# A change to a kernel

A Trainium2 kernel in raw Bass. Each change is traced through the code before it is run; then its result is given, and at the end why.

## The inputs

From the reference program:

~~~python
kernel_name = 'mk_prb_d2_jaxref_r8_e03c52'
~~~

The reference program's inputs, by name, type and shape:

~~~text
L0_attn_x: float32 [8, 512, 128]
L0_attn_W_q: float32 [128, 128]
L0_attn_W_dkv: float32 [128, 32]
L0_attn_W_uk: float32 [32, 128]
L0_attn_W_uv: float32 [32, 128]
L0_attn_W_o: float32 [128, 128]
L0_attn_ln_gamma: float32 [32]
L0_attn_ln_beta: float32 [32]
L0_ffn_Wg: float32 [128, 8]
L0_ffn_bg: float32 [8]
L0_ffn_W1: float32 [8, 128, 512]
L0_ffn_b1: float32 [8, 512]
L0_ffn_W2: float32 [8, 512, 128]
L0_ffn_b2: float32 [8, 128]
L1_attn_cons_vec: float32 [16]
L1_attn_Wq: float32 [128, 128]
L1_attn_bq: float32 [128]
L1_attn_Wk: float32 [128, 128]
L1_attn_bk: float32 [128]
L1_attn_Wv: float32 [128, 128]
L1_attn_bv: float32 [128]
L1_attn_cg_W: float32 [128, 16]
L1_attn_cg_b: float32 [16]
L1_attn_am_W: float32 [16, 16]
L1_attn_am_b: float32 [16]
L1_attn_ca_Win: float32 [128, 384]
L1_attn_ca_bin: float32 [384]
L1_attn_ca_Wout: float32 [128, 128]
L1_attn_ca_bout: float32 [128]
L1_attn_mc_Win: float32 [128, 384]
L1_attn_mc_bin: float32 [384]
L1_attn_mc_Wout: float32 [128, 128]
L1_attn_mc_bout: float32 [128]
L1_attn_Wo: float32 [128, 128]
L1_attn_bo: float32 [128]
L1_ffn_w1_w: float32 [512, 128]
L1_ffn_w1_s: float32 [512]
L1_ffn_w2_w: float32 [512, 128]
L1_ffn_w2_s: float32 [512]
L1_ffn_h1_w: float32 [512, 512]
L1_ffn_h1_s: float32 [512]
L1_ffn_h2_w: float32 [512, 512]
L1_ffn_h2_s: float32 [512]
L1_ffn_w3_w: float32 [128, 512]
L1_ffn_w3_s: float32 [128]
~~~

## The kernel

This version passes the check below. Parts that the changes do not touch are left out, as marked.

~~~python
from contextlib import ExitStack
from dataclasses import dataclass
import numpy as np
import concourse.bass as bass
from concourse import mybir
P = 128
F32 = mybir.dt.float32
F16 = mybir.dt.float16
BF16 = mybir.dt.bfloat16
ACT = mybir.ActivationFunctionType
ALU = mybir.AluOpType
AX = mybir.AxisListType
B, T, D = 8, 512, 128
NC = T // P
NH, HD = 16, 8
NG, GH = 4, 4
MH, MD = 4, 32
E, HC = 8, 4
LAT = 32
EPS = 1e-5
CAUSAL_W = 0.7
META_W = (0.9 - 0.8) / 0.2 * 0.3
WIDE = [("l0_q", 128), ("l0_qr", 128), ("l0_o", 128), ("l1_q", 128), ("l1_k", 128), ("l1_v", 128),
        ("cg", 128), ("l1_o", 128), ("ca_q", 128), ("ca_k", 128), ("ca_v", 128), ("ca_o", 128),
        ("mc_q", 128), ("mc_k", 128), ("mc_v", 128), ("mc_o", 128), ("dkv", LAT), ("gate", E)]
COLS = [("bq", 1), ("bk", 1), ("ca_bq", 1), ("ca_bk", 1), ("mc_bq", 1), ("mc_bk", 1),
# ... lines 27 to 33 left out
    at, out = 0, {}
# ... lines 35 to 38 left out
def constants():
    ident = np.eye(P, dtype=np.float32)
    q, k = np.arange(P)[:, None], np.arange(P)[None, :]
    mask = np.where(k > q, np.float32(-1e30), np.float32(0))
# ... lines 43 to 48 left out
    cos_rows = np.tile(np.concatenate([cos, cos]), (NH, 1))
    sin_rows = np.tile(np.concatenate([-sin, sin]), (NH, 1))
# ... lines 51 to 59 stand in the diff
    b: int
    gr: int
    start: int
# ... lines 63 to 101 stand in the diff
AT.update({("fb", o): 134 + 2 * o for o in range(HC)})
AT.update({("glu", o): 135 + 2 * o for o in range(HC)})
AT.update({("glu_low", o): 136 + 2 * o for o in range(HC)})
for n_, at_ in ((1, 143), (2, 157)):
    AT.update({(f"g{n_}", o): at_ + 2 * o for o in range(HC)})
# ... lines 107 to 126 stand in the diff
XNS = numbered(["x_norm", "x1_norm"])
XLS = numbered(["xl0", "xl1"])
OCS = numbered(["ca_mul", "mc_mul"])
ROPES = numbered(["q0_sum", "k0_sum"])
def build(nc, x_in, wide_in, lat_in, cols_in, rows_in, const_in, split_in, am_in, cons_in, b2_in, out):
    WIDE_AT, n_wide = places(WIDE)
    COLS_AT, n_cols = places(COLS)
    ROWS_AT, n_rows = places(ROWS)
# ... lines 135 to 165 stand in the diff
    for g in GROUPS:
        totals[g.n % 2] += 16 if g.main >= 0 else 16 * MH
        QMAX[g.n] = totals[g.n % 2]
    SENT, LOWS, sent, lows = {}, {}, [0, 0], [0, 0]
    for at, name, w, b, n in sorted((time(at, b), name, w, b, n) for at, name, w, n in SPLITS for b in range(B)):
# ... lines 171 to 175 left out
    ctx = ExitStack()
    with ctx:
        def sb(name, shape, dt=F32):
            return ctx.enter_context(nc.sbuf_tensor(name, shape, dt))
        wide = sb("wide", [P, n_wide])
        latw = sb("latw", [LAT, 3 * 128])
        cols = sb("cols", [P, n_cols])
        rows = sb("rows", [P, n_rows])
# ... lines 184 to 190 stand in the diff
        neghalf = sb("neghalf", [P, NC])
        mod_bias = sb("mod_bias", [P, 1])
        half_s1 = sb("half_s1", [P, HC])
        s12 = sb("s12", [P, HC])
        ca_bo7 = sb("ca_bo7", [P, 1])
        mc_bo15 = sb("mc_bo15", [P, 1])
        def W(name):
            a, b = WIDE_AT[name]
            return wide[:, a:b]
        def V(name, i=0, n=P):
            a, _ = COLS_AT[name]
            return cols[0:n, a + i:a + i + 1]
# ... lines 203 to 205 left out
        def C(name):
            a, b = CONST_AT[name]
            return const[:, a:b]
# ... lines 209 to 213 left out
        xT = sb("xT", [P, T])
        xT1 = sb("xT1", [P, T])
# ... lines 216 to 218 left out
        mv = sb("mv", [P, NC, 2])
        ve = sb("ve", [P, NC])
        rstd = sb("rstd", [P, NC])
        latn = sb("latn", [P, NC, LAT])
        latT = sb("latT", [LAT, T])
        r_a = sb("r_a", [P, T])
        r_b = sb("r_b", [P, T])
# ... lines 226 to 233 left out
        vc = sb("vc", [P, NC, D])
        negmax = sb("negmax", [P, 2, NC, GH], F16)
        mrow = sb("mrow", [GH, 2, T], F16)
        probs = sb("probs", [P, 2, GH, T])
        osb = sb("osb", [P, 2, T])
        rden = sb("rden", [P, NC, NH])
        onorm = sb("onorm", [P, NC, NH, HD])
        oT = sb("oT", [P, T])
# ... lines 242 to 248 stand in the diff
        h32 = sb("h32", [P, HC, T])
        hm = sb("hm", [P, 2, T])
        lg = sb("lg", [P, NC, E])
# ... lines 252 to 254 left out
        gates = sb("gates", [P, NC, E])
        cmp1 = r_a[:, 0:NC * E * E].rearrange("p (c e f) -> p c e f", e=E, f=E)
        cmp2 = r_b[:, 0:NC * E * E].rearrange("p (c e f) -> p c e f", e=E, f=E)
        am, cons = r_a[0:16, 128:256], r_a[0:16, 256:257]
# ... lines 259 to 261 left out
        psum = ctx.enter_context(nc.psum_tensor("banks", [P, 8, 512], F32))
        SCO, TRA, OUT, M, U, N = 0, 2, 4, 5, 6, 7
        SCALE = {True: float(HD) ** -0.5, False: float(MD) ** -0.5}
        sems = {}
        def sem(name):
            if name not in sems:
                sems[name] = ctx.enter_context(nc.semaphore(name))
            return sems[name]
        stage = probs[:, :, :, :].rearrange("p a g t -> p a (g t)")
        late = h32[:, :, :].rearrange("p h t -> p (h t)")
# ... lines 272 to 284 stand in the diff
            n = 3 * len(parts)
            j = 0
            for (a_hi, a_lo, b_hi, b_lo) in parts:
                for a, b in ((a_hi, b_hi), (a_hi, b_lo), (a_lo, b_hi)):
                    last = mm(bank, cols_, a, b, j == 0, j == n - 1)
                    j += 1
            return last
        def ch(c):
            return slice(c * P, (c + 1) * P)
# ... lines 294 to 297 left out
        def taken(engine, bank, name, b):
            engine.wait_ge(sem(f"{bank}_taken"), BANK[bank][name, b] + 1)
        def full(engine, bank, name, b):
            engine.wait_ge(sem(f"{bank}_full"), FULL[bank][name, b] + 1)
# ... lines 302 to 309 stand in the diff
                    c, pair = j // 2, j % 2
                    kw, _ = width(g, c)
                    if j == 0:
                        if main(g):
                            pe.wait_ge(sem(f"kq{g.gr}"), 32 * (g.main // NG + 1))
# ... lines 315 to 325 left out
                def max_rows(g):
                    pe.wait_ge(sem("max"), 16 * (g.n + 1))
                    own("m", "mrow", g.n)
                    for c in range(NC):
                        last = mm(M, ch(c), negmax[:, g.n % 2, c, :], ident16[:, :], True, True, rows_=slice(0, GH))
                    last.then_inc(sem("m_full"), 1)
                def trans(g, j):
                    c, pair = j // 2, j % 2
                    _, q0 = width(g, c)
                    if j == 0:
                        pe.wait_ge(sem(f"qmax{g.n % 2}"), QMAX[g.n])
                    for s in range(2):
                        h, tile = 2 * pair + s, 2 * (8 * g.n + j) + s
                        if tile >= 2:
                            pe.wait_ge(sem("exp"), tile - 1)
                        if main(g):
                            lhsT, rhs = kp[32 * h:32 * h + 32, g.gr, ch(c)], qs[32 * h:32 * h + 32, g.gr, q0:T]
                        else:
                            lhsT, rhs = kc[0:97, h, ch(c)], qc[0:97, h, q0:T]
                        mm(TRA + s, slice(q0, T), lhsT, rhs, True, True).then_inc(sem("trans"), 1)
# ... lines 346 to 349 left out
                        pe.wait_ge(sem("exp"), GH * (NC * g.n + c + 1))
# ... lines 351 to 373 left out
                        last = nc.tensor.transpose(psum[:, bank, ch(c)], xn[:, c, :], C("ident"))
# ... lines 375 to 381 left out
                def opening(G):
                    if (b := due(G, "xT0")) is not None:
                        pe.wait_ge(sem("xn"), XNS["x_norm", b] + 1)
                        own("u", "xT0", b)
                        transpose_x(U).then_inc(sem("u_full"), 1)
# ... lines 387 to 408 stand in the diff
                            own("n", name, b)
                            project(N, latw[:, 128 * k:128 * k + 128], latT[:, :]).then_inc(sem("n_full"), 1)
                    if (b := due(G, "v0a")) is not None:
                        own("m", "v0a", b)
                        for c in range(NC):
                            last = mm(M, slice(P * c, P * c + 96), latT[:, ch(c)], latw[:, 256:352], True, True)
                        last.then_inc(sem("m_full"), 1)
                    if (b := due(G, "v0b")) is not None:
                        own("m", "v0b", b)
# ... lines 418 to 423 stand in the diff
                    if i == 0:
                        pe.wait_ge(sem("xl"), XLS["xl0", b] + 1)
                    own("u", ("up", i), b)
                    three(U, slice(0, T), [(part(w_hi, "W1", i, P), part(w_lo, "W1", i, P), xh[:, 0, :], xl[:, 0, :])]) \
                        .then_inc(sem("u_full"), 1)
                def down(b, e, c):
                    if b == 0 and e == 0 and c == 0:
                        pe.wait_ge(sem("w_lo"), 4)
# ... lines 432 to 448 left out
                def heads(G):
# ... lines 450 to 456 left out
                                    last = nc.tensor.transpose(psum[:, M, ch(c)], osb[:, g.main % 2, ch(c)], C("ident"))
                                last.then_inc(sem("m_full"), 1)
                    for L in range(2):
                        if (b := due(G, f"back{L}")) is not None:
                            taken(pe, "m", (f"h{L}", NG - 1), b)
                            own("m", f"back{L}", b)
                            for c in range(NC):
                                last = nc.tensor.transpose(psum[:, M, ch(c)], onorm[:, c, :, :].rearrange("p h d -> p (h d)"),
# ... lines 465 to 482 stand in the diff
                        own("n", "xT1", b)
                        transpose_x(N).then_inc(sem("n_full"), 1)
# ... lines 485 to 497 left out
                        pe.wait_ge(sem("w_lo"), NW)
# ... lines 499 to 502 left out
                        .then_inc(sem("u_full"), 1)
# ... lines 504 to 513 left out
                        last.then_inc(sem("u_full"), 1)
# ... lines 515 to 534 left out
                                last.then_inc(sem("m_full"), 1)
                def mixing(G):
# ... lines 537 to 540 left out
                            project(M, W(f"{name}_o"), oc[:, :]).then_inc(sem("m_full"), 1)
                    for name, w in (("mcq", "mc_q"), ("mck", "mc_k")):
                        if (b := due(G, name)) is not None:
                            taken(pe, "m", "back1", b)
                            own("m", name, b)
                            project(M, W(w), ctxT[:, :]).then_inc(sem("m_full"), 1)
                    if (b := due(G, "mcv")) is not None:
                        own("m", "mcv", b)
                        values(M, ctxT, W("mc_v")).then_inc(sem("m_full"), 1)
                    if (b := due(G, "wo1")) is not None:
# ... lines 551 to 569 stand in the diff
                    between(G)
# ... lines 571 to 573 left out
            def _(dve):
# ... lines 575 to 595 left out
                def max_out(g):
                    full(dve, "m", "mrow", g.n)
                    if g.n >= 2:
                        dve.wait_ge(sem(f"qmax{g.n % 2}"), QMAX[g.n - 2])
                    v.tensor_copy(mrow[:, g.n % 2, :], psum[0:GH, M, :]).then_inc(sem("m_taken"), 1)
                def norm_stats(src):
                    for c in range(NC):
                        ins = v.bn_stats(stats[:, c, :], src(c))
                    link(ins)
                    for c in range(NC):
                        ins = v.bn_aggr(mv[:, c, :], stats[:, c, :])
                    link(ins)
                    v.tensor_scalar(ve[:, :], mv[:, :, 1], EPS, None, ALU.add).then_inc(sem("ve"), 1)
# ... lines 609 to 636 left out
                                        op=ALU.subtract).then_inc(sem("lg"), 1)
# ... lines 638 to 644 left out
                        .then_inc(sem("gates"), 1)
                def opening(G):
                    if (b := due(G, "x_stat")) is not None:
                        dve.wait_ge(sem("x_in"), 16 * (b + 1))
                        norm_stats(lambda c: xs[:, b % 4, c, :])
                    if (b := due(G, "x_norm")) is not None:
# ... lines 651 to 663 stand in the diff
                        if b >= 3:
# ... lines 665 to 700 left out
                                                op=ALU.mult).then_inc(sem("m_taken"), 1)
# ... lines 702 to 705 left out
                        v.tensor_tensor(out=xf, in0=xf, in1=psum[:, M, :], op=ALU.add).then_inc(sem("m_taken"), 1)
# ... lines 707 to 713 left out
                        dve.wait_ge(sem("mod"), b + 1)
# ... lines 715 to 723 left out
                            .then_inc(sem("m_taken"), 1)
# ... lines 725 to 751 left out
                                dve.wait_ge(sem("gelu"), 2 * b + n)
# ... lines 753 to 758 left out
                            .then_inc(sem("m_taken"), 1)
                def mixing(G):
# ... lines 761 to 775 left out
                                               op0=ALU.mult, op1=ALU.add).then_inc(sem("m_taken"), 1)
# ... lines 777 to 780 left out
                            .then_inc(sem("m_taken"), 1)
                    if (b := due(G, "ctx2")) is not None:
                        taken(dve, "m", "mc_o", b)
                        v.scalar_tensor_tensor(out=ctxT[:, :], in0=ctxT[:, :], scalar=1.0 - META_W, in1=r_b[:, :],
                                               op0=ALU.mult, op1=ALU.add).then_inc(sem("ctx2"), 1)
                    if (b := due(G, "wo1_out")) is not None:
                        full(dve, "m", "wo1", b)
# ... lines 788 to 825 stand in the diff
            @block.scalar
            def _(act):
                a = nc.scalar
                def exp_unit(g, j):
                    c, pair = j // 2, j % 2
                    _, q0 = width(g, c)
                    kk = NC * g.n + c
                    if pair == 0:
# ... lines 834 to 840 stand in the diff
                                     ACT.Exp, scale=SCALE[main(g)]).then_inc(sem("exp"), 1)
# ... lines 842 to 858 left out
                def opening(G):
# ... lines 860 to 868 left out
                        act.wait_ge(sem("lg"), b + 1)
# ... lines 870 to 875 left out
                        ins.then_inc(sem("m_taken"), 1)
                    if (b := due(G, "v0b_out")) is not None:
                        full(act, "m", "v0b", b)
                        for c in range(NC):
                            ins = a.activation(vp[:, c, 12:16, 0:HD], psum[:, M, 32 * c:32 * c + 32].rearrange("p (h d) -> p h d", d=HD),
                                               ACT.Copy)
                        ins.then_inc(sem("m_taken"), 1)
                def experts(G):
# ... lines 884 to 889 stand in the diff
                            if hc == 0 and e >= 2:
                                full(act, "n", ("down", e - 2, 0), b)
# ... lines 892 to 894 left out
                            a.activation(h_hi[:, (e + 1) % 2, hc, :], psum[:, U, :], ACT.Relu, bias=V("b1", i)) \
                                .then_inc(sem("u_taken"), 1)
# ... lines 897 to 903 stand in the diff
                    if (b := due(G, "xT1_out")) is not None:
                        full(act, "n", "xT1", b)
                        a.activation(xT1[:, :], psum[:, N, :], ACT.Copy)
                        a.activation(xh[:, 1, :], psum[:, N, :], ACT.Copy).then_inc(sem("n_taken"), 1)
# ... lines 908 to 925 left out
                            a.activation(h32[:, :, :], h32[:, :, :], ACT.Gelu).then_inc(sem("gelu"), 1)
                def mixing(G):
                    if (b := due(G, "ca_o_out")) is not None:
# ... lines 929 to 931 left out
                        a.activation(mixa[:, :], psum[:, M, :], ACT.Identity, scale=CAUSAL_W, bias=ca_bo7[:, :]) \
                            .then_inc(sem("m_taken"), 1)
                    for name, w, bias in (("mcq", 0, "mc_bq"), ("mck", 1, "mc_bk")):
                        if (b := due(G, f"{name}_out")) is not None:
                            take_projection(b, name, "m", M, w, bias)
                    if (b := due(G, "mc_o_out")) is not None:
# ... lines 938 to 959 stand in the diff
                zero = pool.to_reg(0.0)
                p_ = nc.gpsimd
# ... lines 962 to 967 left out
                    pool.wait_ge(sem("exp"), GH * (NC * g.n + c + 1))
# ... lines 969 to 1003 left out
                        p_.tensor_scalar(g_t[:, :], g_t[:, :], 0.5, 0.5, ALU.mult, ALU.add).then_inc(sem("mod"), 1)
# ... lines 1005 to 1012 left out
                def ffn(G):
# ... lines 1014 to 1022 left out
                                         in1=R("bo").unsqueeze(1).broadcast_to([P, NC, D]), op=ALU.add).then_inc(sem("x_bo"), 1)
                    if (b := due(G, "f3_add")) is not None:
# ... lines 1025 to 1027 left out
                        p_.tensor_tensor(out=xf, in0=xf, in1=r_a[:, :], op=ALU.add).then_inc(sem("x_ffn"), 1)
                def mixing(G):
                    for kind in ("ca", "mc"):
                        if (b := due(G, f"{kind}_mul")) is not None:
                            g = MAIN[kind, b, 0]
# ... lines 1033 to 1046 stand in the diff
                    experts(G)
                    splits(G)
# ... lines 1049 to 1051 left out
            def _(sp):
# ... lines 1053 to 1075 left out
                        sp.wait_ge(sem("trans"), 16 * (MAINS[g.main - NG].n + 1))
# ... lines 1077 to 1089 left out
                        sp.wait_ge(sem("trans"), 16 * (MIXES[g.mix - 1].n + 1))
# ... lines 1091 to 1095 left out
                def load_x(b):
                    if b:
                        sp.wait_ge(sem("x_in"), 16 * b)
                    if b >= 4:
                        sp.wait_ge(sem("stored"), 16 * (b - 3))
# ... lines 1101 to 1126 stand in the diff
                            send_q(b, L, f"q{L}")
                        if (b := due(G, f"k{L}_send")) is not None:
# ... lines 1129 to 1138 left out
                    if (b := due(G, "store")) is not None:
                        taken(sp, "m", "wo1", b)
# ... lines 1141 to 1148 stand in the diff
    import numpy as _np
    import concourse.bacc as _bacc
# ... lines 1151 to 1156 left out
    ca, mc = a["L1_attn_ca_Win"], a["L1_attn_mc_Win"]
    cab, mcb = a["L1_attn_ca_bin"], a["L1_attn_mc_bin"]
    wide = _np.concatenate([
        a["L0_attn_W_q"], swapped(a["L0_attn_W_q"]), a["L0_attn_W_o"], a["L1_attn_Wq"], a["L1_attn_Wk"], a["L1_attn_Wv"],
        _np.repeat(a["L1_attn_cg_W"], HD, axis=1), a["L1_attn_Wo"], ca, a["L1_attn_ca_Wout"], mc, a["L1_attn_mc_Wout"],
        a["L0_attn_W_dkv"], a["L0_ffn_Wg"]], axis=1)
    latw = _np.concatenate([a["L0_attn_W_uk"], swapped(a["L0_attn_W_uk"]), a["L0_attn_W_uv"]], axis=1)
# ... lines 1164 to 1169 left out
    cols = _np.concatenate([
        column(a["L1_attn_bq"]), column(a["L1_attn_bk"]), column(cab[:128]), column(cab[128:256]),
        column(mcb[:128]), column(mcb[128:256]), column(a["L1_attn_ca_bout"]), column(a["L1_attn_mc_bout"]),
        column(_np.repeat(a["L1_attn_cg_b"], HD)), column(_np.repeat(a["L1_attn_am_b"], HD)),
        padded(a["L0_attn_ln_gamma"]), padded(a["L0_attn_ln_beta"]), column(a["L0_ffn_b1"]),
        column(a["L1_ffn_w1_s"]), column(a["L1_ffn_w2_s"]), column(a["L1_ffn_h1_s"]), column(a["L1_ffn_h2_s"])], axis=1)
# ... lines 1176 to 1178 left out
    split = _np.concatenate([
        a["L0_ffn_W1"].transpose(1, 0, 2).reshape(128, -1), chunks(a["L0_ffn_W2"].reshape(-1, 128)),
        a["L1_ffn_w1_w"].T, a["L1_ffn_w2_w"].T, chunks(a["L1_ffn_h1_w"].T), chunks(a["L1_ffn_h2_w"].T),
        chunks(a["L1_ffn_w3_w"].T)], axis=1)
# ... lines 1183 to 1193 left out
~~~

## The check

Each version is built for the chip and then run in the instruction-level simulator with its race detector on. The run must end, and the outputs must be finite and agree with the reference within bounds. A version can fail by a data race, a semaphore race, a deadlock, NaN or inf, wrong values, a read of memory that it has not written, or a refusal by the build. The simulator fills memory that was never written with NaN and refuses most reads of bytes that still belong to an earlier tile.

## Change 1, to the kernel above

~~~diff
--- before.py
+++ after.py
@@ -51,9 +51,11 @@
     return np.ascontiguousarray(np.concatenate([ident, mask, tri, cos_rows, sin_rows], axis=1), dtype=np.float32)
 S = 80
 LAG = 15
-PLAN = [("a0", 0, 0, 0), ("a0", 0, 1, 8), ("a0", 0, 2, 16), ("a0", 0, 3, 24), ("ca", 1, 0, 32), ("a1", 1, 0, 40),
-        ("a1", 1, 1, 48), ("a1", 1, 2, 56), ("mc", 2, 0, 64), ("a1", 1, 3, 72)]
+LG = LAT + E
+PLAN = [("a0", "front", 8 * gr, gr) for gr in range(NG)] + [("ca", "ca", 112, 0)]
+PLAN += [("a1", "mid", at, gr) for gr, at in enumerate((120, 128, 136))] + [("a1", "last", 152, NG - 1), ("mc", "tail", 224, 0)]
 A1_AT = (120, 128, 136, 152)
+MOVE = {"front": {}, "prep": {0: 13}, "ca": {-1: -22}, "mid": {-1: -22}, "last": {-1: -30}, "ffn": {-1: -24}, "tail": {-2: -13, -1: -50}}
 @dataclass
 class Group:
     kind: str
@@ -63,39 +65,41 @@
     n: int
     main: int
     mix: int
+def moved(stage, b):
+    return S * b + MOVE[stage].get(b, MOVE[stage].get(b - B, 0))
 def groups_in_order():
+    every = sorted((at + moved(stage, b), kind, b, gr) for kind, stage, at, gr in PLAN for b in range(B))
     out, mains, mixes = [], 0, 0
-    for p in range(B + 2):
-        for kind, back, gr, at in PLAN:
-            if not 0 <= p - back < B:
-                continue
-            main = kind in ("a0", "a1")
-            out.append(Group(kind, p - back, gr, S * p + at, len(out), mains if main else -1, -1 if main else mixes))
-            mains, mixes = mains + main, mixes + (not main)
+    for start, kind, b, gr in every:
+        main = kind in ("a0", "a1")
+        out.append(Group(kind, b, gr, start, len(out), mains if main else -1, -1 if main else mixes))
+        mains, mixes = mains + main, mixes + (not main)
     return out
 AT = {"x_load": -56, "x_stat": -48, "x_root": -47, "x_norm": -46, "xT0": -39, "xT0_out": -38, "xl0": -37, "lat": -37,
       "lat_stat": -36, "lat_root": -35, "lat_norm": -34, "latT": -33, "latT_out": -32, "q0": -34, "q0_out": -33,
       "q0r": -32, "q0r_out": -31, "q0_sum": -30, "q0_send": -27, "k0": -19, "k0_out": -18, "k0r": -17, "k0r_out": -16,
       "k0_sum": -15, "k0_send": -12, "rank0": -2, "rank1": 0, "rank2": 2, "gex": 4, "gates": 6,
       "v0a": 4, "v0a_out": 5, "v0b": 30, "v0b_out": 31, "gT": 36, "gT_out": 37,
-      "back0": 52, "back0_out": 53, "wo0": 54, "wo0_out": 55, "x1_stat": 63, "x1_root": 64, "x1_norm": 66,
+      "back0": 53, "back0_out": 54, "wo0": 55, "wo0_out": 56, "x1_stat": 63, "x1_root": 64, "x1_norm": 66,
       "xT1": 69, "xT1_out": 70, "xl1": 71, "cg": 71, "cg_out": 72, "mod": 73, "q1": 73, "q1_out": 74, "q1_low": 75,
       "q1_send": 76, "k1": 75, "k1_out": 76, "k1_low": 77, "k1_send": 78, "caq": 77, "caq_out": 78, "caq_low": 79,
-      "caq_send": 80, "cak": 79, "cak_out": 80, "cak_low": 81, "cak_send": 82, "ca_spread": 90, "cav": 108, "cav_out": 109,
-      "v1": 129, "v1_out": 131, "bo": 100,
+      "caq_send": 80, "cak": 79, "cak_out": 80, "cak_low": 81, "cak_send": 82, "ca_spread": 106, "cav": 112, "cav_out": 113,
+      "v1": 129, "v1_out": 130, "bo": 100,
       "ca_div": 137, "ca_mul": 141, "ca_o": 142, "ca_o_out": 143,
       "gelu1": 152, "gelu2": 166, "f3": 171, "f3_out": 173, "f3_add": 174,
-      "back1": 180, "ctx": 182, "mcq": 204, "mcq_out": 205, "mcq_low": 206, "mcq_send": 208, "mck": 206, "mck_out": 207,
+      "back1": 181, "ctx": 182, "mcq": 204, "mcq_out": 205, "mcq_low": 206, "mcq_send": 208, "mck": 206, "mck_out": 207,
       "mck_low": 208, "mck_send": 209, "mc_spread": 215, "mcv": 220, "mcv_out": 221,
-      "mc_div": 249, "mc_mul": 253, "mc_o": 254, "mc_o_out": 255, "ctx2": 256, "wo1": 259, "wo1_out": 260, "store": 261}
+      "mc_div": 249, "mc_mul": 253, "mc_o": 254, "mc_o_out": 255, "ctx2": 256, "wo1": 257, "wo1_out": 258, "store": 259}
 AT.update({("spread0", g): (-10, -9, -1, 15)[g] for g in range(NG)})
-AT.update({("spread1", g): (104, 112, 120, 128)[g] for g in range(NG)})
-AT.update({("h0", g): 26 + 8 * g for g in range(NG)})
-AT.update({("h0_out", g): 27 + 8 * g for g in range(NG)})
-AT.update({("h1", g): A1_AT[g] + 26 for g in range(NG)})
-AT.update({("h1_out", g): A1_AT[g] + 27 for g in range(NG)})
+AT.update({("spread1", g): A1_AT[g] - 8 for g in range(NG)})
+AT.update({("h0", g): 27 + 8 * g for g in range(NG)})
+AT.update({("h0_out", g): 28 + 8 * g for g in range(NG)})
+AT.update({("h1", g): A1_AT[g] + 27 for g in range(NG)})
+AT.update({("h1_out", g): A1_AT[g] + 28 for g in range(NG)})
 AT.update({("up", i): 9 + i for i in range(E * HC)})
 AT.update({("down", e, c): 14 + 4 * e + (0, 1, 1, 2)[c] for e in range(E) for c in range(NC)})
+AT.update({("split", n): (-9, -7, 1, 4, 12, 22, 32)[n] for n in range(7)})
+AT.update({("load", n): (4, 14, 24)[n - 4] for n in range(4, 7)})
 AT.update({("add", e): 17 + 4 * e for e in range(E)})
 AT.update({("fa", o): 133 + 2 * o for o in range(HC)})
 AT.update({("silu", o): 134 + 2 * o for o in range(HC)})
@@ -107,20 +111,37 @@
     AT.update({(f"hid{n_}", o): at_ + 2 * o + 2 for o in range(HC)})
     AT.update({(f"gelu{n_}_hi", o): at_ + 10 + o // 2 for o in range(HC)})
     AT.update({(f"gelu{n_}_low", o): at_ + 11 + o // 2 for o in range(HC)})
+STAGE = {name: "front" for name in AT}
+for name_ in AT:
+    head = name_ if isinstance(name_, str) else name_[0]
+    if head.split("_")[0] in ("x1", "xT1", "xl1", "cg", "mod", "q1", "k1", "caq", "cak") and not head.startswith("ca_"):
+        STAGE[name_] = "prep"
+    elif head.split("_")[0] in ("ca", "cav"):
+        STAGE[name_] = "ca"
+    elif head.split("_")[0] in ("v1", "bo"):
+        STAGE[name_] = "mid"
+    elif head in ("spread1", "h1", "h1_out"):
+        STAGE[name_] = "last" if name_[1] == NG - 1 else "mid"
+    elif head in ("back1", "ctx"):
+        STAGE[name_] = "last"
+    elif head.split("_")[0] in ("fa", "fb", "silu", "glu", "gelu1", "gelu2", "g1", "g2", "hid1", "hid2", "f3"):
+        STAGE[name_] = "ffn"
+    elif head.split("_")[0] in ("mcq", "mck", "mcv", "mc", "ctx2", "wo1", "store"):
+        STAGE[name_] = "tail"
 def time(name, b):
-    return AT[name] + S * b
+    return AT[name] + moved(STAGE[name], b)
 def numbered(names, more=()):
     every = sorted([(time(name, b), i, name, b) for i, name in enumerate(names) for b in range(B)]
-                   + [(at, -1, name, b) for at, name, b in more])
+                   + [(at, i, name, b) for at, i, name, b in more], key=lambda e: e[:2])
     return {(name, b): n for n, (_, _, name, b) in enumerate(every)}
 DUE = {(time(name, b), name): b for name in AT for b in range(B)}
 def due(G, name):
     return DUE.get((G, name))
-M_USES = ([("h0", g) for g in range(NG)] + [("h1", g) for g in range(NG)]
-          + ["v0a", "v0b", "gT", "back0", "wo0", "cav", "ca_o", "back1", "f3", "mcq", "mck", "mcv", "mc_o", "wo1"])
-U_USES = (["xT0", "lat", "latT", "v1"] + [("up", i) for i in range(E * HC)] + [("fa", o) for o in range(HC)]
-          + [("fb", o) for o in range(HC)] + [("g1", o) for o in range(HC)] + [("g2", o) for o in range(HC)])
-N_USES = ["q0", "q0r", "k0", "k0r", "xT1", "cg", "q1", "k1", "caq", "cak"] + [("down", e, 0) for e in range(E)]
+M_USES = (["v0a", "v0b", "wo0", "gT", "f3"] + [(f"h{L}", g) for g in range(NG) for L in range(2)]
+          + ["back0", "back1", "cav", "ca_o", "mc_o", "mcq", "mck", "mcv", "wo1"])
+U_USES = (["latT"] + [("up", i) for i in range(E * HC)] + [(name, o) for o in range(HC) for name in ("fa", "fb", "g1", "g2")]
+          + ["xT0", "lat", "v1"])
+N_USES = ["k0", "k0r"] + [("down", e, 0) for e in range(E)] + ["q0", "q0r", "xT1", "cg", "q1", "k1", "caq", "cak"]
 SPLITS = [("q0_sum", "q0", 0, 32), ("k0_sum", "k0", 1, 32), ("q1_out", "q1", 0, 32), ("k1_out", "k1", 1, 32),
           ("caq_out", "caq", 0, 16), ("cak_out", "cak", 1, 16), ("mcq_out", "mcq", 0, 16), ("mck_out", "mck", 1, 16)]
 NORMS = numbered(["x_stat", "lat_stat", "x1_stat"])
@@ -135,31 +156,20 @@
     CONST_AT, n_const = places(CONST)
     SPLIT_AT, n_split = places(SPLIT)
     GROUPS = groups_in_order()
-    FIRST_G, LAST_G = AT["x_load"] - 1, S * (B - 1) + AT["store"] + 1
+    FIRST_G, LAST_G = time("x_load", 0) - 1, time("store", B - 1) + 1
+    SETUP = time("xT0", 0) + 1
     UNIT = {g.start + j: (g, j) for g in GROUPS for j in range(8)}
-    HOLES = {time(f"gelu{n}", b) + k for n in (1, 2) for b in range(B) for k in range(2)}
-    TRANS, VALUE = {}, {}
-    at, held, spaced = FIRST_G, 0, FIRST_G
-    for g in GROUPS:
-        for j in range(8):
-            c = j // 2
-            older = VALUE.get((g.n, c - 2) if c > 1 else (g.n - 1, NC + c - 2), FIRST_G)
-            want = max(g.start + j + LAG, older + j % 2)
-            while at < want or at in HOLES or held == 2:
-                at, held = at + 1, 0
-            TRANS.setdefault(at, []).append((g, j))
-            held += 1
-            if j % 2:
-                spaced = max(at + 2, spaced + 1)
-                VALUE[g.n, c] = spaced
-    VALUE_AT = {VALUE[g.n, c]: (g, c) for g in GROUPS for c in range(NC)}
+    TRANS = {at + LAG: unit for at, unit in UNIT.items()}
+    VALUE = {(g.n, c): g.start + 2 * c + LAG + 3 for g in GROUPS for c in range(NC)}
+    VALUE_AT = {at: (GROUPS[n], c) for (n, c), at in VALUE.items()}
     COPY_AT = {VALUE[g.n, NC - 1] + 1: g for g in GROUPS}
+    assert len(UNIT) == 8 * len(GROUPS)
     MAIN = {(g.kind, g.b, g.gr): g for g in GROUPS}
     MAINS = [g for g in GROUPS if g.main >= 0]
     MIXES = [g for g in GROUPS if g.mix >= 0]
-    MBANK = numbered(M_USES, [(g.start + 9, "mrow", g.n) for g in GROUPS])
+    MBANK = numbered(M_USES, [(g.start + 10, 2.5, "mrow", g.n) for g in GROUPS])
     UBANK = numbered(U_USES)
-    NBANK = numbered(N_USES, [(VALUE[g.n, 0], "den", g.n) for g in MIXES])
+    NBANK = numbered(N_USES, [(VALUE[g.n, 0], 1.5, "den", g.n) for g in MIXES])
     BANK = {"m": MBANK, "u": UBANK, "n": NBANK}
     FULL = {"m": MBANK, "u": UBANK, "n": numbered(N_USES)}
     QMAX, totals = {}, [0, 0]
@@ -184,7 +194,7 @@
         const = sb("const", [P, n_const])
         w_hi = sb("w_hi", [P, n_split], F16)
         w_lo = sb("w_lo", [P, n_split], F16)
-        b2 = sb("b2", [E, 128])
+        b2 = sb("b2", [NC * E, T])
         ident16 = sb("ident16", [P, P], F16)
         mask_row = sb("mask_row", [P, T], BF16)
         ones = sb("ones", [P, 32])
@@ -242,7 +252,7 @@
         oc = sb("oc", [P, T])
         ctxT = sb("ctxT", [P, T])
         mixa = sb("mixa", [P, T])
-        gT = sb("gT", [E, T])
+        gT = sb("gT", [NC * E, P])
         g_t = sb("g_t", [P, T])
         h_hi = sb("h_hi", [P, 2, HC, T], F16)
         h_lo = sb("h_lo", [P, 2, HC, T], F16)
@@ -272,13 +282,11 @@
         CH = GH * T
         LOADS = [(at, min(CH, n_split - at)) for at in range(0, n_split, CH)]
         NW = len(LOADS)
+        other = h_hi[:, :, :, :].rearrange("p a h t -> p (a h t)").bitcast(F32)
+        HOME = [stage[:, 0, :], stage[:, 1, :], late, other, late, late, late]
         EARLY = 4
-        SPLIT_SLOT = {0: -8, 1: -6, 2: -2, 3: 2}
-        SPLIT_SLOT.update({n: 50 + 6 * (n - EARLY) for n in range(EARLY, NW)})
-        LOAD_SLOT = {2: -7, 3: -5}
-        LOAD_SLOT.update({n: 46 + 6 * (n - EARLY) for n in range(EARLY, NW)})
         def staged(n):
-            return stage[:, n % 2, 0:LOADS[n][1]] if n < EARLY else late[:, 0:LOADS[n][1]]
+            return HOME[n][:, 0:LOADS[n][1]]
         def mm(bank, cols_, lhsT, rhs, start, stop, rows_=slice(0, P)):
             return nc.tensor.matmul(psum[rows_, bank, cols_], lhsT, rhs, start=start, stop=stop)
         def three(bank, cols_, parts):
@@ -302,8 +310,11 @@
         with nc.Block() as block:
             @block.tensor
             def _(pe):
+                used = {"m": 0, "u": 0, "n": 0}
                 def own(bank, name, b):
                     n = BANK[bank][name, b]
+                    assert n == used[bank], (bank, name, b)
+                    used[bank] += 1
                     if n:
                         pe.wait_ge(sem(f"{bank}_taken"), n)
                 def score(g, j):
@@ -387,22 +398,16 @@
                     if (b := due(G, "lat")) is not None:
                         own("u", "lat", b)
                         taken(pe, "u", "xT0", b)
+                        first, _ = WIDE_AT["dkv"]
                         for c in range(NC):
-                            mm(U, slice(LAT * c, LAT * c + LAT), xT[:, ch(c)], W("dkv"), True, True)
-                        for c in range(NC):
-                            last = mm(U, slice(P + E * c, P + E * c + E), xT[:, ch(c)], W("gate"), True, True)
-                        last.then_inc(sem("u_full"), 1)
-                    if (b := due(G, "latT")) is not None:
-                        own("u", "latT", b)
-                        taken(pe, "u", "lat", b)
-                        for c in range(NC):
-                            last = nc.tensor.transpose(psum[0:LAT, U, ch(c)], latn[:, c, :], C("ident"))
+                            last = mm(U, slice(LG * c, LG * c + LG), xT[:, ch(c)], wide[:, first:first + LG], True, True)
                         last.then_inc(sem("u_full"), 1)
                     for name, w in (("q0", "l0_q"), ("q0r", "l0_qr")):
                         if (b := due(G, name)) is not None:
                             taken(pe, "u", "xT0", b)
                             own("n", name, b)
                             project(N, W(w), xT[:, :]).then_inc(sem("n_full"), 1)
+                def few_rows(G):
                     for k, name in enumerate(("k0", "k0r")):
                         if (b := due(G, name)) is not None:
                             taken(pe, "u", "latT", b)
@@ -418,6 +423,26 @@
                         for c in range(NC):
                             last = mm(M, slice(32 * c, 32 * c + 32), latT[:, ch(c)], latw[:, 352:384], True, True)
                         last.then_inc(sem("m_full"), 1)
+                    if (b := due(G, "wo0")) is not None:
+                        if b == 0:
+                            pe.wait_ge(sem("b2_in"), NC * 16)
+                        taken(pe, "m", "gT", b)
+                        own("m", "wo0", b)
+                        mm(M, slice(0, T), gT[:, :], b2[:, :], True, False)
+                def few_cols(G):
+                    if (u := UNIT.get(G - 10)) is not None and u[1] == 0:
+                        max_rows(u[0])
+                    if (b := due(G, "latT")) is not None:
+                        own("u", "latT", b)
+                        taken(pe, "u", "lat", b)
+                        for c in range(NC):
+                            last = nc.tensor.transpose(psum[0:LAT, U, ch(c)], latn[:, c, :], C("ident"))
+                        last.then_inc(sem("u_full"), 1)
+                    if (b := due(G, "gT")) is not None:
+                        pe.wait_ge(sem("gates"), b + 1)
+                        own("m", "gT", b)
+                        nc.tensor.transpose(psum[0:NC * E, M, 0:P], gates[:, :, :].rearrange("p c e -> p (c e)"), C("ident")) \
+                            .then_inc(sem("m_full"), 1)
                 def up(b, i):
                     if b == 0 and i == 0:
                         pe.wait_ge(sem("w_lo"), 2)
@@ -465,18 +490,10 @@
                                                            C("ident"))
                             last.then_inc(sem("m_full"), 1)
                 def between(G):
-                    if (b := due(G, "gT")) is not None:
-                        pe.wait_ge(sem("gates"), b + 1)
-                        own("m", "gT", b)
-                        for c in range(NC):
-                            last = nc.tensor.transpose(psum[0:E, M, ch(c)], gates[:, c, :], C("ident"))
-                        last.then_inc(sem("m_full"), 1)
                     if (b := due(G, "wo0")) is not None:
                         taken(pe, "m", "back0", b)
-                        own("m", "wo0", b)
                         for c in range(NC):
-                            mm(M, ch(c), oT[:, ch(c)], W("l0_o"), True, False)
-                            last = mm(M, ch(c), gT[:, ch(c)], b2[:, :], False, True)
+                            last = mm(M, ch(c), oT[:, ch(c)], W("l0_o"), False, c == NC - 1)
                         last.then_inc(sem("m_full"), 1)
                     if (b := due(G, "xT1")) is not None:
                         pe.wait_ge(sem("xn"), XNS["x1_norm", b] + 1)
@@ -551,19 +568,22 @@
                         pe.wait_ge(sem("ctx2"), b + 1)
                         own("m", "wo1", b)
                         values(M, ctxT, W("l1_o")).then_inc(sem("m_full"), 1)
-                pe.wait_ge(sem("s_in"), 8 * 16)
-                nc.tensor.matmul(psum[:, 0, 0:1], am, cons, start=True, stop=True).then_inc(sem("s_am"), 1)
-                pe.wait_ge(sem("s_set"), 3)
+                pe.wait_ge(sem("s_const"), 16)
                 for G in range(FIRST_G, LAST_G):
+                    if G == SETUP:
+                        pe.wait_ge(sem("s_in"), 6 * 16)
+                        nc.tensor.matmul(psum[:, 0, 0:1], am, cons, start=True, stop=True).then_inc(sem("s_am"), 1)
+                    if G == GROUPS[0].start:
+                        pe.wait_ge(sem("s_set"), 3)
                     if G in UNIT:
                         score(*UNIT[G])
-                    for u in TRANS.get(G, ()):
-                        trans(*u)
+                    if G in TRANS:
+                        trans(*TRANS[G])
+                    few_rows(G)
                     if G in VALUE_AT:
                         value(*VALUE_AT[G])
+                    few_cols(G)
                     experts(G)
-                    if (u := UNIT.get(G - 9)) is not None and u[1] == 0:
-                        max_rows(u[0])
                     ffn(G, 0)
                     heads(G)
                     opening(G)
@@ -651,13 +671,13 @@
                         normalise(b, "x")
                     if (b := due(G, "lat_stat")) is not None:
                         full(dve, "u", "lat", b)
-                        v.tensor_tensor(out=lg[:, :, :], in0=psum[:, U, P:P + NC * E].rearrange("p (c e) -> p c e", e=E),
+                        v.tensor_tensor(out=lg[:, :, :], in0=psum[:, U, 0:NC * LG].rearrange("p (c e) -> p c e", e=LG)[:, :, LAT:LG],
                                         in1=R("bg").unsqueeze(1).broadcast_to([P, NC, E]), op=ALU.add)
-                        norm_stats(lambda c: psum[:, U, LAT * c:LAT * c + LAT])
+                        norm_stats(lambda c: psum[:, U, LG * c:LG * c + LAT])
                     if (b := due(G, "lat_norm")) is not None:
                         dve.wait_ge(sem("rstd"), NORMS["lat_stat", b] + 1)
                         for c in range(NC):
-                            ins = v.tensor_scalar(latn[:, c, :], psum[:, U, LAT * c:LAT * c + LAT], mv[:, c, 0:1],
+                            ins = v.tensor_scalar(latn[:, c, :], psum[:, U, LG * c:LG * c + LAT], mv[:, c, 0:1],
                                                   rstd[:, c:c + 1], ALU.subtract, ALU.mult)
                         ins.then_inc(sem("u_taken"), 1)
                     if (b := due(G, "q0_out")) is not None:
@@ -788,38 +808,42 @@
                         dve.wait_ge(sem("x_ffn"), b + 1)
                         xf = xs[:, b % 4, :, :].rearrange("p c d -> p (c d)")
                         v.tensor_tensor(out=xf, in0=xf, in1=psum[:, M, :], op=ALU.add).then_inc(sem("m_taken"), 1)
+                def set_up():
+                    dve.wait_ge(sem("s_in"), 6 * 16)
+                    dve.wait_ge(sem("s_const"), 16)
+                    nc.vector.tensor_copy(ident16[:, :], C("ident"))
+                    nc.vector.memset(mask_row[:, 0:T - P], 0.0)
+                    nc.vector.tensor_copy(mask_row[:, T - P:T], C("mask"))
+                    nc.vector.tensor_scalar(ca_bo7[:, :], V("ca_bo"), CAUSAL_W, None, ALU.mult)
+                    nc.vector.tensor_scalar(half_s1[:, :], cols[:, COLS_AT["s1"][0]:COLS_AT["s1"][1]], 0.5, None, ALU.mult)
+                    nc.vector.scalar_tensor_tensor(out=s12[:, :], in0=cols[:, COLS_AT["s1"][0]:COLS_AT["s1"][1]], scalar=0.5,
+                                                   in1=cols[:, COLS_AT["s2"][0]:COLS_AT["s2"][1]], op0=ALU.mult, op1=ALU.mult)
+                    nc.vector.tensor_scalar(mc_bo15[:, :], V("mc_bo"), META_W, None, ALU.mult)
+                    nc.vector.tensor_tensor(out=r_a[:, 0:1], in0=V("cg_b"), in1=V("am_b"), op=ALU.add).then_inc(sem("s_set"), 1)
+                    dve.wait_ge(sem("s_set"), 1)
+                    dve.wait_ge(sem("s_am"), 1)
+                    nc.vector.tensor_tensor(out=r_b[:, 0:1], in0=psum[:, 0, 0:1], in1=r_a[:, 0:1], op=ALU.add).then_inc(sem("s_set"), 1)
+                    dve.wait_ge(sem("s_set"), 2)
+                    nc.vector.tensor_scalar(mod_bias[:, :], r_b[:, 0:1], 0.5, None, ALU.mult).then_inc(sem("s_set"), 1)
                 nc.vector.memset(ones[:, :], 1.0)
                 nc.vector.memset(neghalf[:, :], -0.5).then_inc(sem("s_half"), 1)
                 nc.vector.memset(kc, 1.0).then_inc(sem("s_one"), 1)
-                dve.wait_ge(sem("s_in"), 8 * 16)
-                nc.vector.tensor_copy(ident16[:, :], C("ident"))
-                nc.vector.memset(mask_row[:, 0:T - P], 0.0)
-                nc.vector.tensor_copy(mask_row[:, T - P:T], C("mask"))
-                nc.vector.tensor_scalar(ca_bo7[:, :], V("ca_bo"), CAUSAL_W, None, ALU.mult)
-                nc.vector.tensor_scalar(half_s1[:, :], cols[:, COLS_AT["s1"][0]:COLS_AT["s1"][1]], 0.5, None, ALU.mult)
-                nc.vector.scalar_tensor_tensor(out=s12[:, :], in0=cols[:, COLS_AT["s1"][0]:COLS_AT["s1"][1]], scalar=0.5,
-                                               in1=cols[:, COLS_AT["s2"][0]:COLS_AT["s2"][1]], op0=ALU.mult, op1=ALU.mult)
-                nc.vector.tensor_scalar(mc_bo15[:, :], V("mc_bo"), META_W, None, ALU.mult)
-                nc.vector.tensor_tensor(out=r_a[:, 0:1], in0=V("cg_b"), in1=V("am_b"), op=ALU.add).then_inc(sem("s_set"), 1)
-                dve.wait_ge(sem("s_set"), 1)
-                dve.wait_ge(sem("s_am"), 1)
-                nc.vector.tensor_tensor(out=r_b[:, 0:1], in0=psum[:, 0, 0:1], in1=r_a[:, 0:1], op=ALU.add).then_inc(sem("s_set"), 1)
-                dve.wait_ge(sem("s_set"), 2)
-                nc.vector.tensor_scalar(mod_bias[:, :], r_b[:, 0:1], 0.5, None, ALU.mult).then_inc(sem("s_set"), 1)
                 for G in range(FIRST_G, LAST_G):
+                    if G == SETUP:
+                        set_up()
                     ffn_first(G)
                     if G in UNIT:
                         reduce_unit(*UNIT[G])
-                    if (u := UNIT.get(G - 9)) is not None and u[1] == 0:
-                        max_out(u[0])
                     heads(G)
                     experts(G)
                     opening(G)
                     between(G)
                     ffn(G)
                     mixing(G)
+                    if (u := UNIT.get(G - 10)) is not None and u[1] == 0:
+                        max_out(u[0])
                     for n, (a, w) in enumerate(LOADS):
-                        if G == SPLIT_SLOT[n]:
+                        if G == time(("split", n), 0):
                             dve.wait_ge(sem("w_hi"), n + 1)
                             v.tensor_tensor(out=w_lo[:, a:a + w], in0=staged(n), in1=w_hi[:, a:a + w],
                                             op=ALU.subtract).then_inc(sem("w_lo"), 1)
@@ -834,7 +858,7 @@
                         if kk >= 2:
                             act.wait_ge(sem("pv"), kk - 1)
                         elif kk == 0:
-                            act.wait_ge(sem("w_lo"), EARLY)
+                            act.wait_ge(sem("w_lo"), 2)
                     for s in range(2):
                         act.wait_ge(sem("trans"), 2 * (8 * g.n + j) + s + 1)
                         a.activation(probs[:, c % 2, 2 * pair + s, q0:T], psum[:, TRA + s, q0:T],
@@ -884,6 +908,8 @@
                     for i in range(E * HC):
                         if (b := due(G, ("up", i))) is not None:
                             e, hc = i // HC, i % HC
+                            if b == 0 and i == 0:
+                                act.wait_ge(sem("w_lo"), EARLY)
                             full(act, "u", ("up", i), b)
                             if b or i >= 2:
                                 act.wait_ge(sem("h_lo"), E * HC * b + i - 1)
@@ -897,7 +923,7 @@
                 def between(G):
                     if (b := due(G, "gT_out")) is not None:
                         full(act, "m", "gT", b)
-                        a.activation(gT[:, :], psum[0:E, M, :], ACT.Copy).then_inc(sem("m_taken"), 1)
+                        a.activation(gT[:, :], psum[0:NC * E, M, 0:P], ACT.Copy).then_inc(sem("m_taken"), 1)
                     if (b := due(G, "back0_out")) is not None:
                         full(act, "m", "back0", b)
                         a.activation(oT[:, :], psum[:, M, :], ACT.Copy).then_inc(sem("m_taken"), 1)
@@ -938,22 +964,26 @@
                         full(act, "m", "mc_o", b)
                         a.activation(r_b[:, :], psum[:, M, :], ACT.Identity, scale=META_W, bias=mc_bo15[:, :]) \
                             .then_inc(sem("m_taken"), 1)
-                act.wait_ge(sem("s_set"), 3)
-                act.wait_ge(sem("s_zero"), 3)
+                act.wait_ge(sem("s_half"), 1)
+                a.activation(rden[:, 0, 0:4], neghalf[:, :], ACT.Exp)
+                act.wait_ge(sem("s_zero"), 4)
                 for G in range(FIRST_G, LAST_G):
+                    if G == SETUP + 1:
+                        act.wait_ge(sem("s_in"), 6 * 16)
+                        act.wait_ge(sem("s_set"), 3)
                     gelu(G)
                     if G in COPY_AT:
                         out_copy(COPY_AT[G])
-                    for u in TRANS.get(G, ()):
-                        exp_unit(*u)
+                    if G in TRANS:
+                        exp_unit(*TRANS[G])
                     experts(G)
                     ffn(G)
                     opening(G)
                     between(G)
                     mixing(G)
                     for n, (at, w) in enumerate(LOADS):
-                        if G == SPLIT_SLOT[n]:
-                            act.wait_ge(sem(f"staged{n % 2}"), 16 * (n // 2 + 1))
+                        if G == time(("split", n), 0):
+                            act.wait_ge(sem(f"staged{n}"), 16)
                             a.activation(w_hi[:, at:at + w], staged(n), ACT.Copy).then_inc(sem("w_hi"), 1)
             @block.gpsimd
             def _(pool):
@@ -1033,14 +1063,17 @@
                             taken(pool, "n", "den", g.n)
                             pool.wait_ge(sem("out_taken"), g.n + 1)
                             p_.tensor_tensor(out=oc[:, :], in0=oc[:, :], in1=r_b[:, :], op=ALU.mult).then_inc(sem("oc"), 1)
+                p_.memset(b2[:, :], 0.0).then_inc(sem("s_zero"), 1)
                 p_.memset(kp[:, :, :], 0.0).then_inc(sem("s_zero"), 1)
                 p_.memset(vp[:, :, :, :], 0.0).then_inc(sem("s_zero"), 1)
-                pool.wait_ge(sem("s_zero"), 2)
+                pool.wait_ge(sem("s_zero"), 3)
                 p_.memset(vp[:, :, :, HD:HD + 1], 1.0).then_inc(sem("s_zero"), 1)
                 pool.wait_ge(sem("s_half"), 1)
-                pool.wait_ge(sem("s_in"), 8 * 16)
                 for G in range(FIRST_G, LAST_G):
-                    for g, j in TRANS.get(G, ()):
+                    if G == SETUP:
+                        pool.wait_ge(sem("s_in"), 6 * 16)
+                    if G in TRANS:
+                        g, j = TRANS[G]
                         if g.kind == "a0" and j % 2 == 1:
                             causal(g, j // 2)
                     norms(G)
@@ -1101,26 +1134,27 @@
                     sp.dma_start(xs[:, b % 4, :, :], x_in[b].rearrange("(c p) d -> p c d", p=P)).then_inc(sem("x_in"), 16)
                 def load_w(n):
                     a, w = LOADS[n]
-                    if n > EARLY:
-                        sp.wait_ge(sem("w_lo"), n)
-                    elif 2 <= n < EARLY:
-                        sp.wait_ge(sem("w_lo"), n - 1)
-                    sp.dma_start(staged(n), split_in[:, a:a + w]).then_inc(sem(f"staged{n % 2}"), 16)
+                    if n >= EARLY:
+                        sp.wait_ge(sem("w_lo"), 3 if n == EARLY else n)
+                    sp.dma_start(staged(n), split_in[:, a:a + w]).then_inc(sem(f"staged{n}"), 16)
                 load_x(0)
-                for dst, src in ((const[:, :], const_in), (wide[:, :], wide_in), (cols[:, :], cols_in), (latw[:, :], lat_in),
-                                 (b2[:, :], b2_in), (am, am_in), (cons, cons_in)):
+                sp.dma_start(const[:, :], const_in).then_inc(sem("s_const"), 16)
+                for dst, src in ((wide[:, :], wide_in), (cols[:, :], cols_in), (latw[:, :], lat_in),
+                                 (am, am_in), (cons, cons_in)):
                     sp.dma_start(dst, src).then_inc(sem("s_in"), 16)
                 sp.dma_start(rows[:, :], rows_in.broadcast_to([P, n_rows])).then_inc(sem("s_in"), 16)
-                load_w(0)
-                load_w(1)
+                for n in range(EARLY):
+                    load_w(n)
                 sp.wait_ge(sem("s_one"), 1)
-                sp.wait_ge(sem("s_zero"), 1)
+                sp.wait_ge(sem("s_zero"), 2)
+                for c in range(NC):
+                    sp.dma_start(b2[E * c:E * c + E, ch(c)], b2_in).then_inc(sem("b2_in"), 16)
                 for L in range(2):
                     sp.dma_start(relk[L, :, 3, :], kc[:, 0, :]).then_inc(sem("planes"), 16)
                     sp.dma_start(relq[L, :, 3, :], kp[:, 0, :]).then_inc(sem("planes"), 16)
                 sp.wait_ge(sem("planes"), 64)
                 for G in range(FIRST_G, LAST_G):
-                    if (u := UNIT.get(G - 10)) is not None and u[1] == 0:
+                    if (u := UNIT.get(G - 11)) is not None and u[1] == 0:
                         max_row(u[0])
                     for L in range(2):
                         if (b := due(G, f"q{L}_send")) is not None:
@@ -1141,8 +1175,8 @@
                         sp.dma_start(out[b].rearrange("(c p) d -> p c d", p=P), xs[:, b % 4, :, :]).then_inc(sem("stored"), 16)
                     if (b := due(G, "x_load")) is not None and b:
                         load_x(b)
-                    for n, at in LOAD_SLOT.items():
-                        if G == at:
+                    for n in range(EARLY, NW):
+                        if G == time(("load", n), 0):
                             load_w(n)
                 sp.wait_ge(sem("stored"), 16 * B)
 def kernel(**inputs):
~~~

### Trace

1. Hunks in order.
 - PLAN, MOVE, `moved`, `groups_in_order`: start slots, with per-batch shifts for batches 0, 6 and 7.
 - AT, STAGE, `numbered`, and the M/U/N use lists: slot times and bank turn numbers (`m_taken`, `u_taken`, `n_taken`).
 - TRANS/VALUE: fixed offsets from the start.
 - `b2` [32,512], `gT` [32,128]: one block-diagonal product.
 - `HOME`/`staged`: weight staging in `stage`, `late` and `h_hi`, with one semaphore per load.
 - `own` assertion; PE `latT`, `gT`, `wo0` moved; SETUP blocks on PE, DVE, ACT and Pool; `max_rows`/`max_out` at start+10, `max_row` at +11.
 - DVE `lat_stat`/`lat_norm` use pitch LG = 40. ACT copies `gT` and waits `w_lo`. Pool zeroes `b2`. SP's start-up loads are reordered.

2. Do the groups overlap? Regular starts modulo 80 are 0, 8, 16, 24, 32, 40, 48, 56, 72 and 64. Batch 7 has `a0` at 560 to 584, `ca` at 112+560-22 = 650, mid at 658, 666, 674 and last at 152+560-30 = 682. The `mc` groups are 224+480-13 = 691 for batch 6 and 224+560-50 = 734 for batch 7. Batch 6's last is 632 and batch 5's `mc` is 624. No unit is shared, so `assert len(UNIT)` holds.

3. Bank M, regular slots modulo 80: mrow at 2, 10, 18, 26, 34, 42, 50, 58, 66, 74; h1 at 67, 75, 3, 19; h0 at 27, 35, 43, 51; v0a 4, f3 11, mc_o 14, wo1 17, back1 21, v0b 30, cav 32, gT 36, mcq 44, mck 46, back0 53, wo0 55, mcv 60, ca_o 62. All are distinct. Slot 18 holds both `wo1_out` and mrow. DVE now calls `max_out` after `mixing(G)`, so wo1 is taken first and PE's mrow can proceed. It closes.

4. Does `wo0`, opened in `few_rows` and finished in `between`, let another M user in? Slot 55 has only wo0. The first product is start=True over all 512 columns, K = 32. The four later ones use start=False, which the Trainium skill's PSUM page says accumulate where the bit is set. `gates` transposed to [32,128] puts row 8c+e opposite `b2[E * c:E * c + E, ch(c)]`, so chunk c receives the sum over e of gates[p,c,e]·b2[e]. Pool zeroes `b2` before the DMAs (`s_zero` 2 counts in-order Pool increments), and PE waits `NC * 16` = 64, all four DMAs. Correct.

5. Does the router split still line up? `dkv` (32) and `gate` (8) are adjacent at the end of WIDE, so columns first:first+40 are both. Reads use `LG * c` and `LAT:LG`. Correct.

6. Staging. n_split is 4096+4096+512+512+2048+2048+512 = 13824, so seven loads. `h_hi` holds 4096 fp16 = 2048 fp32, exactly CH. Split 3 is at slot 4 and the first relu into `h_hi` is at 9 or later behind `w_lo` 4. `late` takes load 2, then load 4 behind `w_lo` 3, load 5 behind 5 and load 6 behind 6; split slots 1, 12, 22, 32 precede or match. `probs` waits `w_lo` 2. One semaphore per load removes mixed counts. It closes.

7. SETUP = -38. PE waits `s_in` 96 there: wide, cols, latw, am, cons and rows make six increments of 16. The identity is waited for by `s_const`. DVE's `set_up` needs `s_am`, issued by PE in the same slot before anything that waits on DVE's later slots. No cycle.

8. Banks N and U. N regular: down 14 to 42, q0 46, q0r 48, den 50 and 2, k0 61, k0r 63, then 69 to 79. Batch 0's prep shift gives 82 to 92, ahead of batch 1's down at 94. U: up 9 to 40, xT0 41, lat 43, latT 47, v1 49, fa/fb 53 to 60, g1 63 to 69, g2 77 to 3. Distinct. Batch 7's ffn (669 to 699) meets v1 at 667 only as a neighbour. Closes.

9. TRANS and VALUE: unit c of a group is transposed at start+2c+15 and +16, valued at +18. `act.wait_ge(sem("pv"), kk - 1)` at +2c+15 needs the value of c-2, issued at +2c+14. No cycle.

10. Bank M at the end: h1 of batch 7 at 685, 693, 701, 709; mrow at 684, 692, 701, 744; f3 707; back1 711; mcq_7 714; mck_7 716; mc_o_6 721; wo1_6 724; mcv_7 730. Slot 701 has mrow (index 2.5) before h1, matching PE's order. The counts agree with `own`.

11. Are single buffers safe when stages shift by different amounts? `ctxT = sb("ctxT", [P, T])` has one copy. Batch b's context must be in it before `project(M, W(w), ctxT[:, :])` for mcq, which waits for back1's taken, and must stay until `values(M, ctxT, W("l1_o"))`. Before the change, ctx_b was at 182 and wo1_b at 259, with ctx_{b+1} at 262. For regular batches now, wo1 is 257 and the next ctx 262. Safe.

12. The same for batches 6 and 7. STAGE puts `ctx` in "last" (-30 for batch 7) and `ctx2`, `wo1` in "tail" (-13 for batch 6). ctx_7 = 182+560-30 = 712. ctx2_6 = 256+480-13 = 723. wo1_6 = 257+480-13 = 724. So batch 7's context is due in `ctxT` eleven slots before batch 6's is finished. PE itself projects mcq_7 from `ctxT` at 714, before wo1_6 at 724.

13. Could a wait close it? The body of `ctx` is left out. The printed bank chain orders back1_7 (711) only after earlier M users, and wo1_6 is a later one. A wait there on wo1_6 could never be met, since ctx2_6 comes later on DVE's stream; it would hang. Without it, `ctx2` for batch 6 computes `in0=ctxT[:, :]`, holding batch 7's context, plus batch 6's `r_b`. That result goes through wo1_6 into output 6. `mcv` for batch 7 at 730 also reads the altered `ctxT`.

14. Is it a race too? ctx2_6 waits for mc_o_6 taken (after 721), which follows the reads at 714 and 716 in the M chain. mcv_6 (687) is read before back1_7. wo1_6 waits `ctx2` 7. The visible accesses are ordered through M turns, so the race detector has nothing certain to report; the bytes are finite but belong to the wrong batch.

15. Forecast: set-up, staging, bias and bank turns close. The overlap of `ctxT` between batches 6 and 7 is certain on every schedule. Finite wrong outputs for batches 6 and 7 are the likely result; a hang is second, only if the unseen `ctx` body waits for wo1.

Verdict before the run: it gives wrong values (chance of passing: 7 in 100).

### Result

The version passed the check.

## Why change 1 passed

A near version failed with a data race:

~~~text
RaceCondition: Single-core race (core 0)
READ(vc) without proper synchronization with prior op WRITE(vc) which is DVE instruction #2911, but this READ is only synchronized with DVE instructions through #2910.
Prior Instruction I-19968 : DVE TensorTensor wait:S[m_full]>=227 out=[dt.float32@vc_set:[[512, 128], [1, 512]]] in=[dt.float32@banks_set+2560:[[4096, 128], [1, 512]], dt.float32@rows_set+128:[[648, 128], [0, 4], [1, 128]]] op=AluOpType.add  update:S[m_taken]++1
[cut]
~~~

From that version to this one:

~~~diff
--- before.py
+++ after.py
@@ -84,5 +84,5 @@
       "xT1": 69, "xT1_out": 70, "xl1": 71, "cg": 71, "cg_out": 72, "mod": 73, "q1": 73, "q1_out": 74, "q1_low": 75,
       "q1_send": 76, "k1": 75, "k1_out": 76, "k1_low": 77, "k1_send": 78, "caq": 77, "caq_out": 78, "caq_low": 79,
-      "caq_send": 80, "cak": 79, "cak_out": 80, "cak_low": 81, "cak_send": 82, "ca_spread": 106, "cav": 108, "cav_out": 109,
+      "caq_send": 80, "cak": 79, "cak_out": 80, "cak_low": 81, "cak_send": 82, "ca_spread": 106, "cav": 112, "cav_out": 113,
       "v1": 129, "v1_out": 130, "bo": 100,
       "ca_div": 137, "ca_mul": 141, "ca_o": 142, "ca_o_out": 143,
~~~

The narrow place is the single buffer `vc = sb("vc", [P, NC, D])`, because batch 7's "ca" stage is shifted by -22. The `mc` group of batch 5 starts at 624. By `g.start + 2 * c + LAG + 3` its value products fall in slots 642, 644, 646 and 648.

In the near version batch 7's `cav` was at 108+560-22 = 646 and `cav_out` at 647. That is ahead of the last product at 648, so values for the next group were written while the old group still had a chunk to read. The message names a DVE TensorTensor writing `vc` from bank 5 (`banks_set+2560`, bank M) plus a broadcast row bias. The printed part does not name the reader. Likely it is the value product of chunk 3, synchronised only through DVE #2910, one short of #2911.

With `"cav": 112, "cav_out": 113` the slots become 650 and 651. PE issues all four products before `cav`. The Trainium skill says matmuls start and complete in program order, so DVE's wait on `cav`'s `m_full` covers those reads. The rule that decides is read-before-overwrite on one buffer: it comes from the code and message, with the PE order from the skill. Batch 7's own products come at 668 to 674, and `mcv` of batch 6 at 687.

On a chip. No chip run of this version is shown, and a pass in the simulator leaves that open.

The trace in hindsight. The forecast was wrong. No step visited `vc`. Step 11 asked the single-buffer question but carried it only to `ctxT`. Comparing `cav_out` of batch 7 (651) with `mc` batch 5's last product (648) would have shown the tight place.

Steps 12 to 15 called the `ctxT` overlap certain and wrong outputs from it likely, and the verdict rested on that. Recounted, its slots stand: `ctx` of batch 7 at 712, `ctx2` of batch 6 at 723, `wo1` of batch 6 at 724. The pass refutes the outcome, not the arithmetic, and no run isolates why. Step 12 took the write of `ctx` into `ctxT` as known although its body is left out; step 13 said so and left its waits open. Step 15 also turned an overlap into an error beyond the bounds without sizing it against the check, which prints no bound. Whether batches 6 and 7 carry a wrong term within the bounds is not run separately and stays open.

Step 13's "on DVE's stream" is printed for `ctx2`; that `ctx` runs on the same engine is not printed.

To carry over. When a software-pipelined schedule shifts stages by different amounts per batch, compare each single buffer's next write slot with its last read slot for the shifted batches. Give a forecast of wrong values certainty only after the writer and the size of the error are established.
